# A change to a kernel

A Trainium2 kernel in raw Bass. Each change is traced through the code before it is run; then its result is given, and at the end why.

## The inputs

From the reference program:

~~~python
kernel_name = 'mk_macaron_d1_jaxref_r8_b4f904'
~~~

The reference program's inputs, by name, type and shape:

~~~text
L0_attn_u: float32 [8, 512, 128]
L0_attn_WA: float32 [128, 128]
L0_attn_WB: float32 [128, 128]
L0_attn_WAf: float32 [128, 128]
L0_attn_WBf: float32 [128, 128]
L0_attn_w1: float32 [1, 128]
L0_attn_w2: float32 [1, 128]
L0_attn_b: float32 [1]
L0_attn_Wc: float32 [1, 128]
L0_ffn_centroids: float32 [64, 128]
L0_ffn_expert_biases: float32 [64]
L0_ffn_Ws_up: float32 [128, 64]
L0_ffn_Ws_down: float32 [64, 128]
L0_ffn_W_up: float32 [64, 128, 64]
L0_ffn_W_down: float32 [64, 64, 128]
~~~

## The kernel

This version passes the check below. Parts that the changes do not touch are left out, as marked.

~~~python
from contextlib import ExitStack
import concourse.bass as bass
from concourse import mybir
B, T, D = 8, 512, 128
E, F, TOPK = 64, 64, 8
P = 128
NB = T // P
R = P // E
NJ = F // R
NT = NJ + 1
RING = 5
SLOTS = -(-NT // RING) * RING
LAG = RING + 1
GRING = LAG + 1
ORING = 4
NLOW = (NT // 2 + 1, NT // 2)
AW = D + 2
AS = 256
NPIECE = 4
JP = NJ // NPIECE
NSPLIT = 8
JS = NJ // NSPLIT
# ... lines 23 to 33 stand in the diff
NORM0 = ("stat0", "aggr0", "rstd0", "norm0")
AT_FIRST = {
    "x_t": 15, "x_copy": 15, "x_split": 29, "aff": 18, "sig": 21, "bias": 19, "max": 21, "take": 21,
    "gate": 21, "sum": 21, "inv": 28, "cw_t": 33, "cw_copy": 33,
    "stat0": (7, 8), "aggr0": 8, "rstd0": 9, "norm0": (11, 12),
# ... lines 39 to 45 stand in the diff
    "gate": 30, "sum": 30, "inv": 34,
    "y_t": 5, "x1": 6, "stat1": (7, 7), "aggr1": 8, "rstd1": 8, "norm1": (9, 10), "xu": 11, "u_t": 14,
    "u_copy": 14, "attn": 17, "tanh": 18, "gamma": 16, "x2": (19, 19),
    "stat2": (20, 21), "aggr2": 21, "rstd2": 22, "norm2": (23, 23),
    "y": 2, "mix": 2,
    "stat0": (11, 12), "aggr0": 13, "rstd0": 13, "norm0": (15, 16),
    "keep": 26,
}
AT_THIRD = {
    "x_t": 4, "x_copy": 4, "x_split": 5, "aff": 7, "sig": 9, "bias": 8, "max": 9, "take": 9,
    "gate": 9, "sum": 9, "inv": 15, "cw_t": 19, "cw_copy": 19,
# ... lines 57 to 59 left out
    "late": 3,
}
AT_STEADY_A = {
    "x_t": 6, "x_copy": 6, "x_split": 9, "aff": 10, "sig": 13, "bias": 11, "max": 13, "take": 13,
    "gate": 13, "sum": 13, "inv": 21, "cw_t": 26, "cw_copy": 26,
# ... lines 65 to 68 left out
AT_STEADY_B = {
    "x_t": 1, "x_copy": 1, "x_split": 3, "aff": 6, "sig": 8, "bias": 7, "max": 8, "take": 8,
    "gate": 8, "sum": 8, "inv": 15, "cw_t": 19, "cw_copy": 19,
# ... lines 72 to 88 left out
def over_phases(eng, phase):
# ... lines 90 to 96 left out
    at = {k: v for k, v in AT_STEADY_A.items() if k not in NORM0}
    phase(Phase(2 * c - 1, 1, at, norm2=c - 1, post=c - 2, prep=(c, 2, c - 1), keep=c - 1))
    phase(Phase(2 * c, 0, AT_MID_PREP, mid=c, norm2=c, prep=(c, 2, c)))
    phase(Phase(2 * c + 1, 1, AT_LAST, post=c - 1, keep=c))
def build(nc, x, ident_in, cent_t, ebias, ws_up, ws_down, w_up, w_down, wb, wb_t, wbf, wbf_t, w1, w2, b_in, out):
# ... lines 102 to 104 left out
    with ctx:
        def sb(name, shape, dt=fp32):
            return ctx.enter_context(nc.sbuf_tensor(name, shape, dt))
        def sem(name):
            return ctx.enter_context(nc.semaphore(name))
        wu_raw, wd_raw = sb("wu_raw", [P, NJ, P]), sb("wd_raw", [P, NJ, P])
        wu_hi, wu_lo = sb("wu_hi", [P, NJ, P], fp32r), sb("wu_lo", [P, NJ, P], fp32r)
        wd_hi, wd_lo = sb("wd_hi", [P, NJ, P], fp32r), sb("wd_lo", [P, NJ, P], fp32r)
        SU, SD = 0, P
        A1, A2 = SD + D, SD + D + AW
        I1, I2 = A2 + AW, A2 + 2 * AW
        SW = I2 + AW
        sm_raw = sb("sm_raw", [P, SW])
        sm_hi, sm_lo = sb("sm_hi", [P, A1], fp32r), sb("sm_lo", [P, A1], fp32r)
        ce_raw = sb("ce_raw", [P, E])
        wb_sb, wbf_sb = sb("wb_sb", [P, P]), sb("wbf_sb", [P, P])
        ident = sb("ident", [P, P])
# ... lines 122 to 127 stand in the diff
        cw = [sb(f"cw{q}", [P, T]) for q in range(2)]
        gated = sb("gated", [P, ORING, T])
        g_hi, g_lo = sb("g_hi", [P, GRING, T], fp32r), sb("g_lo", [P, GRING, T], fp32r)
        x_in, x_res = sb("x_in", [P, NB, D]), sb("x_res", [P, NB, D])
        x1, x2, x2_kept = sb("x1", [P, NB, D]), sb("x2", [P, NB, D]), sb("x2_kept", [P, NB, D])
        out_sb = sb("out_sb", [P, NB, D])
        normed = [sb(f"normed{k}", [P, NB, D]) for k in range(3)]
        xu = sb("xu", [P, NB, D])
        y_sb = sb("y_sb", [P, T])
        stats = [sb(f"stats{k}", [P, NB, 6]) for k in range(3)]
        mv = [sb(f"mv{k}", [P, NB, 2]) for k in range(3)]
        var_eps = [sb(f"var_eps{k}", [P, NB]) for k in range(3)]
        rstd = [sb(f"rstd{k}", [P, NB]) for k in range(3)]
        th, gamma = sb("th", [P, NB]), sb("gamma", [P, NB])
        u_mid = sb("u_mid", [P, T + 2])
        e0, e1 = sb("e0", [P, P]), sb("e1", [P, P])
        zeros_r = sb("zeros_r", [P, P], fp32r)
        sig, biased, taken = sb("sig", [P, NB, E]), sb("biased", [P, NB, E]), sb("taken", [P, NB, E])
        top = sb("top", [P, NB, TOPK])
        w_sel, w_dup = sb("w_sel", [P, NB, E + 1]), sb("w_dup", [P, NB, E, R])
        w_sum, w_inv = sb("w_sum", [P, NB]), sb("w_inv", [P, NB])
        up = [ctx.enter_context(nc.psum_tensor(f"up{i}", [P, T], fp32)) for i in range(RING)]
        y_ps = ctx.enter_context(nc.psum_tensor("y_ps", [P, T], fp32))
        side = ctx.enter_context(nc.psum_tensor("side", [P, 2 * T], fp32))
        side0, side1 = side[:, 0:T], side[:, T:2 * T]
        att = side[:, :].rearrange("p (n c) -> p n c", c=AS)
        aff = side1.rearrange("p (n d) -> p n d", n=NB)[:, :, 0:E]
        side_rows = [s.rearrange("p (n d) -> p n d", n=NB) for s in (side0, side1)]
        small_in = [sem(f"small_in{i}") for i in range(4)]
# ... lines 157 to 162 stand in the diff
        wu_lo_done = sem("wu_lo_done")
        up_done, silu_done, gate_done, hi_done = (sem(s) for s in ("up_done", "silu_done", "gate_done", "hi_done"))
        lo_done = [sem("lo_done_vector"), sem("lo_done_pool")]
        down_done, y_copied, y_turned = sem("down_done"), sem("y_copied"), sem("y_turned")
        x_in_done, x_res_done, out_stored = sem("x_in_done"), sem("x_res_done"), sem("out_stored")
        stat_done, mv_done = [sem(f"stat_done{k}") for k in range(3)], [sem(f"mv_done{k}") for k in range(3)]
        eps_done, rstd_done = [sem(f"eps_done{k}") for k in range(3)], [sem(f"rstd_done{k}") for k in range(3)]
        norm_done = [sem(f"norm_done{k}") for k in range(3)]
        def pair(name):
            return [sem(f"{name}{q}") for q in range(2)]
        x_turned, x_copied, x_hi_done, x_lo_done = pair("x_turned"), pair("x_copied"), pair("x_hi_done"), pair("x_lo_done")
        aff_done, half_tanh_done = pair("aff_done"), pair("half_tanh_done")
        sig_done, bias_done, top_done, taken_done = pair("sig_done"), pair("bias_done"), pair("top_done"), pair("taken_done")
        sel_done, sum_done, inv_done = pair("sel_done"), pair("sum_done"), pair("inv_done")
        first_dup_done = sem("first_dup_done")
        dup_done, cw_turned, cw_done = pair("dup_done"), pair("cw_turned"), pair("cw_done")
        x1_done, xu_done, u_turned, u_copied = (sem(s) for s in ("x1_done", "xu_done", "u_turned", "u_copied"))
        att_done, tanh_done, gamma_done, mix_done = (sem(s) for s in ("att_done", "tanh_done", "gamma_done", "mix_done"))
        x2_done, kept_done, out_done = sem("x2_done"), sem("kept_done"), sem("out_done")
        held, power_set = sem("held"), sem("power_set")
        norm_from = [x_in, x1, x2]
# ... lines 184 to 189 left out
        def halves(ph, name, t):
            at = ph.at.get(name, ())
            blocks = [n for h, a in enumerate(at) if a == t for n in range(h * NB // 2, (h + 1) * NB // 2)]
            return blocks, bool(blocks) and blocks[-1] == NB - 1
        def half(h, n):
            return slice(h * n // 2, (h + 1) * n // 2)
# ... lines 196 to 199 left out
        def rows(ap, n):
            return ap[:, n * P:(n + 1) * P]
        spread_operands = (w_dup[:, :, :, :], w_sel[:, :, 0:E].unsqueeze(3).to_broadcast([P, NB, E, R]),
                           w_inv[:, :].unsqueeze(2).unsqueeze(3).to_broadcast([P, NB, E, R]))
        block = ctx.enter_context(nc.Block())
        @block.sync
        def _(sp):
            def rows_of(dram, c):
                return dram[bass.ds(c, 1), :, :].rearrange("o (n p) d -> p (o n) d", p=P)
            def load_x(c, wait=True):
                if wait:
                    sp.wait_ge(norm_done[0], c)
                sp.dma_start(x_in[:, :, :], rows_of(x, c)).then_inc(x_in_done, 16)
            def load_res(c, wait=True):
                if wait:
                    sp.wait_ge(x1_done, c)
                sp.dma_start(x_res[:, :, :], rows_of(x, c)).then_inc(x_res_done, 16)
            def store(c):
                sp.wait_ge(out_done, c + 1)
                sp.dma_start(rows_of(out, c), out_sb[:, :, :]).then_inc(out_stored, 16)
            def load_pieces(i):
                js = slice(i * JP, (i + 1) * JP)
# ... lines 222 to 236 stand in the diff
            sp.wait_ge(consts_set, 1)
# ... lines 238 to 243 stand in the diff
            load_pieces(3)
            load_res(0, wait=False)
            load_x(2)
            load_res(1)
            with sp.Fori(2, B - 1) as c:
                load_x(c + 1)
                store(c - 2)
                sp.wait_ge(out_stored, 16 * (c - 1))
                load_res(c)
            store(B - 3)
            sp.wait_ge(out_stored, 16 * (B - 2))
            load_res(B - 1)
            store(B - 2)
            for h in range(2):
                sp.wait_ge(out_done, B + h)
                sp.dma_start(rows_of(out, B - 1)[:, half(h, NB), :], out_sb[:, half(h, NB), :]).then_inc(out_stored, 16)
            sp.wait_ge(out_stored, 16 * (B + 1))
        @block.gpsimd
        def _(pool):
            def rstd_of(k, c):
                hold(pool, mv_done[k], c + 1)
                nc.gpsimd.tensor_scalar_add(var_eps[k][:, :], mv[k][:, :, 1], LN_EPS).then_inc(eps_done[k], 1)
                pool.wait_ge(eps_done[k], c + 1)
                nc.gpsimd.tensor_tensor(rstd[k][:, :], var_eps[k][:, :], neg_half[:, :], ALU.pow).then_inc(rstd_done[k], 1)
            def x_split(q, n):
                hold(pool, x_copied[q], n + 1)
                nc.gpsimd.tensor_copy(x_hi[q][:, :], x_raw[:, :]).then_inc(x_hi_done[q], 1)
                pool.wait_ge(x_hi_done[q], n + 1)
                nc.gpsimd.tensor_tensor(x_lo[q][:, :], x_raw[:, :], x_hi[q][:, :].bitcast(fp32),
                                        ALU.subtract).then_inc(x_lo_done[q], 1)
            def low_part(ph, t):
                i = t % GRING
                pool.wait_ge(hi_done, NT * ph.p + t + 1)
                nc.gpsimd.tensor_tensor(g_lo[:, i, :], gated[:, t // 2 % ORING, :], g_hi[:, i, :].bitcast(fp32),
                                        ALU.subtract).then_inc(lo_done[1], 1)
            def split_up(i):
                js = slice(i * JS, (i + 1) * JS)
                pool.wait_ge(wu_hi_done, i + 1)
                nc.gpsimd.tensor_tensor(wu_lo[:, js, :], wu_raw[:, js, :], wu_hi[:, js, :].bitcast(fp32),
                                        ALU.subtract).then_inc(wu_lo_done, 1)
            def split_down(i):
                js = slice(i * JS, (i + 1) * JS)
                pool.wait_ge(wd_hi_done, i + 1)
# ... lines 287 to 293 stand in the diff
                for t in range(SLOTS):
                    if (t - 1) % 2 and 0 < t <= NT:
                        low_part(ph, t - 1)
                    if ph.at.get("mix") == t:
                        mix_weights()
                    if t in ph.at.get("wu_lo", ()):
                        split_up(ph.at["wu_lo"].index(t))
                    if t in ph.at.get("wd_lo", ())[VW:]:
                        split_down(ph.at["wd_lo"].index(t))
                    for k, c in ((0, ph.norm0), (1, ph.mid), (2, ph.mid)):
                        if ph.at.get(f"rstd{k}") == t:
                            rstd_of(k, c)
                    if ph.at.get("xu") == t:
                        pool.wait_ge(norm_done[1], ph.mid + 1)
                        nc.gpsimd.tensor_tensor(xu[:, :, :], x1[:, :, :], normed[1][:, :, :], ALU.add).then_inc(xu_done, 1)
                    if ph.at.get("gamma") == t:
                        hold(pool, tanh_done, ph.mid + 1)
                        nc.gpsimd.tensor_scalar(gamma[:, :], th[:, :], 0.5, 0.5, ALU.mult, ALU.add).then_inc(gamma_done, 1)
                    if ph.at.get("keep") == t:
                        if ph.post is not None:
                            pool.wait_ge(out_done, ph.post + 1)
                        hold(pool, x2_done, ph.keep + 1)
                        nc.gpsimd.tensor_copy(x2_kept[:, :, :], x2[:, :, :]).then_inc(kept_done, 1)
                    if ph.at.get("x_split") == t:
                        x_split(1 - ph.q, ph.prep[0])
            nc.gpsimd.memset(neg_half[:, :], -0.5).then_inc(power_set, 1)
            pool.wait_ge(power_set, 1)
# ... lines 321 to 328 stand in the diff
            def x_copy(q, n):
                act.wait_ge(x_turned[q], n + 1)
                nc.scalar.copy(x_raw[:, :], side1).then_inc(x_copied[q], 1)
            def sigmoid(q, n):
                act.wait_ge(bias_done[q], n + 1)
                nc.scalar.activation(sig[:, :, :], aff, ACT.Tanh, scale=0.5).then_inc(half_tanh_done[q], 1)
                act.wait_ge(half_tanh_done[q], n + 1)
                nc.scalar.activation(sig[:, :, :], sig[:, :, :], ACT.Copy, bias=1.0).then_inc(sig_done[q], 1)
            def cw_copy(q, n):
                act.wait_ge(cw_turned[q], n + 1)
                nc.scalar.copy(cw[q][:, :], side0).then_inc(cw_done[q], 1)
            def silu(ph, t):
                i = t % RING
                act.wait_ge(up_done, NT * ph.p + t + 1)
                nc.scalar.activation(up[i][:, :], up[i][:, :], ACT.Silu).then_inc(silu_done, 1)
            def high_part(ph, t):
                if t > 0:
                    act.wait_ge(gate_done, NJ * ph.p + t)
                else:
                    act.wait_ge(silu_done, NT * ph.p + t + 1)
                src = gated[:, t // 2 % ORING, :] if t % 2 else up[t % RING][:, :]
                nc.scalar.copy(g_hi[:, t % GRING, :], src).then_inc(hi_done, 1)
            def y_copy(p):
                act.wait_ge(down_done, NT * p)
                act.wait_ge(y_turned, p - 1)
                nc.scalar.copy(y_sb[:, :], y_ps[:, :]).then_inc(y_copied, 1)
            def u_copy(c):
                act.wait_ge(u_turned, c + 1)
                nc.scalar.copy(u_mid[:, 1:T], side1[:, 1:T])
                nc.scalar.copy(e0[:, 0:1], side1[:, 0:1])
# ... lines 359 to 373 stand in the diff
                    if t in ph.at.get("wu_hi", ()):
                        split_up(ph.at["wu_hi"].index(t))
                    if t in ph.at.get("wd_hi", ()):
                        split_down(ph.at["wd_hi"].index(t))
                    if ph.at.get("y") == t:
                        y_copy(ph.p)
                    if ph.at.get("x_copy") == t:
                        x_copy(1 - ph.q, ph.prep[0])
                    if ph.at.get("sig") == t:
                        sigmoid(1 - ph.q, ph.prep[0])
                    if ph.at.get("cw_copy") == t:
                        cw_copy(1 - ph.q, ph.prep[0])
                    if ph.at.get("u_copy") == t:
                        u_copy(ph.mid)
                    if ph.at.get("tanh") == t:
                        act.wait_ge(att_done, ph.mid + 1)
                        nc.scalar.activation(th[:, :].unsqueeze(2), att[:, :, D:D + 1], ACT.Tanh, bias=b_half[:, :],
                                             scale=0.5).then_inc(tanh_done, 1)
            def split_up(i):
                js = slice(i * JS, (i + 1) * JS)
                act.wait_ge(wu_in[i * NPIECE // NSPLIT], 16)
                nc.scalar.copy(wu_hi[:, js, :], wu_raw[:, js, :]).then_inc(wu_hi_done, 1)
            def split_down(i):
# ... lines 397 to 414 stand in the diff
                act.wait_ge(y_turned, 2 * B - 1)
                nc.scalar.copy(y_sb[:, half(h, T)], y_ps[:, half(h, T)]).then_inc(y_copied, 1)
        @block.vector
        def _(dve):
            def stat(k, c, blocks=range(NB), last=True):
                if k == 0:
                    dve.wait_ge(x_in_done, 16 * (c + 1))
                else:
                    dve.wait_ge(norm_from_done[k], c + 1)
                for n in blocks:
                    made = nc.vector.bn_stats(stats[k][:, n, :], norm_from[k][:, n, :])
                if last:
                    made.then_inc(stat_done[k], 1)
            def aggr(k, c):
                hold(dve, stat_done[k], c + 1)
                for n in range(NB):
                    last = nc.vector.bn_aggr(mv[k][:, n, :], stats[k][:, n, :])
                last.then_inc(mv_done[k], 1)
            def norm(k, c, blocks=range(NB), last=True, part=None):
                dve.wait_ge(rstd_done[k], c + 1)
                for n in blocks:
                    made = nc.vector.tensor_scalar(normed[k][:, n, :], norm_from[k][:, n, :], mv[k][:, n, 0:1],
                                                   rstd[k][:, n:n + 1], ALU.subtract, ALU.mult)
                if last:
                    made.then_inc(norm_done[k], 1)
                elif part is not None:
                    made.then_inc(part, 1)
            def add_bias(q, n):
                dve.wait_ge(aff_done[q], n + 1)
                nc.vector.tensor_tensor(biased[:, :, :], aff, bias_b[:, :].unsqueeze(1).to_broadcast([P, NB, E]),
                                        ALU.add).then_inc(bias_done[q], 1)
            def find_top(q, n):
                hold(dve, bias_done[q], n + 1)
                for m in range(NB):
                    last = nc.vector.max(top[:, m, :], biased[:, m, :])
                last.then_inc(top_done[q], 1)
            def take_top(q, n):
                hold(dve, top_done[q], n + 1)
                for m in range(NB):
                    last = nc.vector.match_replace(taken[:, m, :], top[:, m, :], biased[:, m, :], TAKEN)
                last.then_inc(taken_done[q], 1)
            def select(q, n):
                dve.wait_ge(sig_done[q], n + 1)
                dve.wait_ge(taken_done[q], n + 1)
                nc.vector.scalar_tensor_tensor(w_sel[:, :, 0:E], taken[:, :, :], TAKEN, sig[:, :, :],
                                               ALU.is_equal, ALU.mult).then_inc(sel_done[q], 1)
# ... lines 461 to 466 left out
            def spread(q, n):
                dve.wait_ge(inv_done[q], n + 1)
                nc.vector.tensor_tensor(*spread_operands, ALU.mult).then_inc(dup_done[q], 1)
            def gate(ph, t):
                i = t % RING
                dve.wait_ge(silu_done, NT * ph.p + t + 1)
                nc.vector.tensor_tensor(gated[:, t // 2 % ORING, :] if t % 2 else up[i][:, :], up[i][:, :], cw[ph.q][:, :],
                                        ALU.mult).then_inc(gate_done, 1)
            def low_part(ph, t):
                i = t % GRING
                ps, lo = (slice(0, P), g_lo) if t > 0 else (slice(F, P), g_hi)
                dve.wait_ge(hi_done, NT * ph.p + t + 1)
                nc.vector.tensor_tensor(lo[ps, i, :], up[t % RING][ps, :], g_hi[ps, i, :].bitcast(fp32),
                                        ALU.subtract).then_inc(lo_done[0], 1)
            def split_low(lo, raw, hi, i, made, done):
                js = slice(i * JS, (i + 1) * JS)
                dve.wait_ge(made, i + 1)
                nc.vector.tensor_tensor(lo[:, js, :], raw[:, js, :], hi[:, js, :].bitcast(fp32),
                                        ALU.subtract).then_inc(done, 1)
            def last_sum(p, c):
                dve.wait_ge(y_turned, p)
                dve.wait_ge(kept_done, c + 1)
                nc.vector.scalar_tensor_tensor(out_sb[:, :, :], side_rows[0], 0.5, x2_kept[:, :, :],
                                               ALU.mult, ALU.add).then_inc(out_done, 1)
            def phase(ph):
                q = 1 - ph.q
                n = ph.prep[0] if ph.prep else None
                for t in range(SLOTS):
                    if t == 1:
                        low_part(ph, 0)
                        dve.wait_ge(cw_done[ph.q], ph.use + 1)
# ... lines 498 to 503 left out
                    if ph.at.get("v_copy") == t:
                        dve.wait_ge(small_in[2], 80)
                        nc.vector.tensor_scalar_mul(b_half[:, :], b_col[:, :], 0.5).then_inc(half_b_done, 1)
                        dve.wait_ge(v_done, 1)
                        nc.vector.tensor_copy(sm_raw[:, A1 + D:A1 + AW], side0[:, 256:258]).then_inc(v_copied, 1)
                        nc.vector.tensor_copy(sm_raw[:, A2 + D:A2 + AW], side0[:, 258:260]).then_inc(v_copied, 1)
                    for k, c in ((0, ph.norm0), (1, ph.mid), (2, ph.mid)):
                        blocks, last = halves(ph, f"stat{k}", t)
# ... lines 512 to 515 left out
                        blocks, last = halves(ph, f"norm{k}", t)
# ... lines 517 to 522 left out
                    if ph.at.get("x1") == t:
                        dve.wait_ge(y_turned, ph.p)
                        dve.wait_ge(x_res_done, 16 * (ph.mid + 1))
                        nc.vector.scalar_tensor_tensor(x1[:, :, :], side_rows[0], 0.5, x_res[:, :, :],
                                                       ALU.mult, ALU.add).then_inc(x1_done, 1)
                    blocks, last = halves(ph, "x2", t)
                    if blocks:
# ... lines 530 to 532 left out
                        for m in blocks:
                            made = nc.vector.scalar_tensor_tensor(x2[:, m, :], att[:, m, 0:D], gamma[:, m:m + 1], xu[:, m, :],
                                                                  ALU.mult, ALU.add)
                        if last:
                            made.then_inc(x2_done, 1)
                    if ph.at.get("out") == t:
                        last_sum(ph.p, ph.post)
            nc.vector.memset(sm_raw[:, I1:I1 + AW], 0.0)
            nc.vector.memset(sm_raw[:, I2 + D:I2 + AW], 0.0)
            nc.vector.memset(u_mid[:, 0:1], 0.0)
            nc.vector.memset(u_mid[:, T:T + 2], 0.0)
            nc.vector.memset(g_hi[:, 0, :].bitcast(fp32), 0.0)
            nc.vector.memset(zeros_r[:, :].bitcast(fp32), 0.0)
            for edge in (e0, e1):
                last = nc.vector.memset(edge[:, :], 0.0)
# ... lines 548 to 568 stand in the diff
            dve.wait_ge(kept_done, B)
            for h in range(2):
                dve.wait_ge(y_turned, 2 * B + h)
                nc.vector.scalar_tensor_tensor(out_sb[:, half(h, NB), :], side_rows[h][:, half(h, NB), :], 0.5,
                                               x2_kept[:, half(h, NB), :], ALU.mult, ALU.add).then_inc(out_done, 1)
        @block.tensor
        def _(pe):
            def keep_busy(n, o, a, b):
                for _ in range(n):
                    nc.tensor.matmul(o, a, b, start=True, stop=True)
            def split_product(o, a, b, start, stop):
                nc.tensor.matmul(o, a[0], b[0], start=start, stop=False)
                nc.tensor.matmul(o, a[0], b[1], start=False, stop=False)
                return nc.tensor.matmul(o, a[1], b[0], start=False, stop=stop)
            def small(a, b):
                return sm_hi[:, a:b], sm_lo[:, a:b]
            def turn(dst, src):
                for n in range(NB):
                    last = nc.tensor.transpose(rows(dst, n), src(n), ident[:, :])
                return last
# ... lines 589 to 605 stand in the diff
            def attention(c):
                pe.wait_ge(u_copied, c + 1)
                pe.wait_ge(mix_done, 1)
                for m in range(NB):
                    o, a = att[:, m, 0:AW], m * P
                    edge = m in (0, NB - 1)
                    nc.tensor.matmul(o, u_mid[:, a:a + P], sm_raw[:, A1:A1 + AW], start=True, stop=False)
                    last = nc.tensor.matmul(o, u_mid[:, a + 1:a + 1 + P], sm_raw[:, A2:A2 + AW], start=False, stop=not edge)
                    if m == 0:
                        last = nc.tensor.matmul(o, e0[:, :], sm_raw[:, I1:I1 + AW], start=False, stop=True)
                    if m == NB - 1:
                        last = nc.tensor.matmul(o, e1[:, :], sm_raw[:, I2:I2 + AW], start=False, stop=True)
                last.then_inc(att_done, 1)
# ... lines 619 to 625 stand in the diff
                i = t % GRING
                if t > 0:
                    last = split_product(y_ps[:, :], (wd_hi[:, t - 1, :], wd_lo[:, t - 1, :]), (g_hi[:, i, :], g_lo[:, i, :]),
                                         False, t == NT - 1)
                else:
                    nc.tensor.matmul(y_ps[:, :], sm_hi[:, SD:SD + D], g_hi[:, i, :], start=True, stop=False)
                    last = nc.tensor.matmul(y_ps[:, :], sm_lo[:, SD:SD + D], g_hi[:, i, :], start=False, stop=False)
                last.then_inc(down_done, 1)
# ... lines 634 to 639 left out
            def phase(ph):
                q = 1 - ph.q
                for t in range(SLOTS):
                    if ph.first and t > LAG and (t - LAG - 1) % JS == 0 and t - LAG < NT:
                        i = (t - LAG - 1) // JS
                        pe.wait_ge(wd_lo_done[i >= VW], i + 1 - VW * (i >= VW))
                    if before(t - LAG)[1] < NT and not (ph.first and t < LAG):
                        if t == LAG:
                            pe.wait_ge(y_copied, ph.p)
                        down_product(ph, t - LAG)
                    if ph.first and 0 < t < NT and (t - 1) % JS == 0:
                        i = (t - 1) // JS
                        pe.wait_ge(wu_lo_done, i + 1)
                    if ph.first and t == 0:
                        pe.wait_ge(sm_lo_done, 1)
# ... lines 655 to 668 stand in the diff
                        pe.wait_ge(cw_done[0], 1)
                        nc.tensor.matmul(side0[:, 256:258], wb_sb[:, :], sm_raw[:, I1 + D:I1 + AW], start=True, stop=True)
                        nc.tensor.matmul(side0[:, 258:260], wbf_sb[:, :], sm_raw[:, I2 + D:I2 + AW], start=True, stop=True).then_inc(v_done, 1)
                    if ph.at.get("x_t") == t:
                        turn_x(q, *ph.prep)
                    if ph.at.get("aff") == t:
                        affinities(q, ph.prep[0])
                    if ph.at.get("y_t") == t:
                        if ph.steady_a:
                            pe.wait_ge(x2_done, ph.norm2 + 1)
                        else:
                            pe.wait_ge(cw_done[ph.q], ph.use + 1)
                        turn_y(ph.p)
                    if ph.at.get("cw_t") == t:
                        if ph.steady_a:
                            pe.wait_ge(out_done, ph.post + 1)
                        if ph.first:
                            pe.wait_ge(v_copied, 2)
                        turn_cw(q, ph.prep[0])
                    if ph.at.get("u_t") == t:
                        if ph.steady_b:
                            pe.wait_ge(sig_done[q], ph.prep[0] + 1)
                        pe.wait_ge(norm_done[1], ph.mid + 1)
                        turn(side1, lambda m: normed[1][:, m, :]).then_inc(u_turned, 1)
                    if ph.at.get("attn") == t:
                        if ph.steady_b:
                            pe.wait_ge(cw_done[q], ph.prep[0] + 1)
# ... lines 696 to 712 stand in the diff
            pe.wait_ge(out_done, B - 1)
            for h in range(2):
                pe.wait_ge(y_copied, 2 * B + h)
                for m in range(h * NB // 2, (h + 1) * NB // 2):
                    last = nc.tensor.transpose(rows((side0, side1)[h], m), rows(y_sb, m), ident[:, :])
                last.then_inc(y_turned, 1)
def kernel(L0_attn_u, L0_attn_WA, L0_attn_WB, L0_attn_WAf, L0_attn_WBf, L0_attn_w1, L0_attn_w2, L0_attn_b, L0_attn_Wc,
           L0_ffn_centroids, L0_ffn_expert_biases, L0_ffn_Ws_up, L0_ffn_Ws_down, L0_ffn_W_up, L0_ffn_W_down):
# ... lines 721 to 726 left out
    w_up = np.asarray(L0_ffn_W_up).reshape(E, D, NJ, R).transpose(1, 2, 0, 3).reshape(D, NJ, P)
    w_down = np.asarray(L0_ffn_W_down).reshape(E, NJ, R, D).transpose(0, 2, 1, 3).reshape(P, NJ, D)
    arrays = {
        "x": lay(L0_attn_u), "ident": np.eye(P, dtype=np.float32), "cent_t": lay(np.asarray(L0_ffn_centroids).T),
        "ebias": lay(L0_ffn_expert_biases), "ws_up": lay(L0_ffn_Ws_up), "ws_down": lay(L0_ffn_Ws_down),
        "w_up": lay(w_up), "w_down": lay(w_down), "wb": lay(WB), "wb_t": lay(WB.T), "wbf": lay(WBf), "wbf_t": lay(WBf.T),
        "w1": lay(np.asarray(L0_attn_w1).reshape(D, 1)), "w2": lay(np.asarray(L0_attn_w2).reshape(D, 1)),
# ... lines 734 to 737 left out
    out = nc.dram_tensor("out_0", (B, T, D), mybir.dt.float32, kind="ExternalOutput").ap()
# ... lines 739 to 741 left out
~~~

## The check

Each version is built for the chip and then run in the instruction-level simulator with its race detector on. The run must end, and the outputs must be finite and agree with the reference within bounds. A version can fail by a data race, a semaphore race, a deadlock, NaN or inf, wrong values, a read of memory that it has not written, or a refusal by the build. The simulator fills memory that was never written with NaN and refuses most reads of bytes that still belong to an earlier tile.

## Change 1, to the kernel above

~~~diff
--- before.py
+++ after.py
@@ -23,11 +23,12 @@
 VW = 3
 LN_EPS = 1e-5
 SUM_EPS = 2 * 1e-8
-WARM_START, WARM_ROWS, WARM_ROUTE = 12, 3, 3
+WARM_START, WARM_ROWS = 8, 1
 TAKEN = -3.0e38
 class Phase:
     def __init__(self, p, q, at, prep=None, norm0=None, mid=None, norm2=None, keep=None, post=None, first=False, use=None):
         self.p, self.q, self.at, self.first, self.late = p, q, at, first, at.get("late")
+        self.late_act = at.get("late_act", self.late)
         self.use = p // 2 if isinstance(p, int) else use
         self.steady_a, self.steady_b = prep is not None and post is not None, prep is not None and mid is not None and norm2 is None
         self.prep, self.norm0, self.mid, self.norm2, self.keep, self.post = prep, norm0, mid, norm2, keep, post
@@ -39,7 +40,7 @@
     "v": 11, "v_copy": 14, "wu_hi": (None, None, 2, 5, 8, 12, 16, 20),
     "wu_lo": (None, None, 5, 7, 11, 15, 19, 23), "wd_hi": (None, 3, 6, 10, 14, 18, 22, 24),
     "wd_lo": (None, 5, 9, 13, 17, 21, 25, 27),
-    "late": 3,
+    "late": 2, "late_act": 1,
 }
 AT_SECOND = {
     "x_t": 27, "x_copy": 27, "x_split": 28, "aff": 29, "sig": 30, "bias": 29, "max": 30, "take": 30,
@@ -122,6 +123,7 @@
         bias_b = sb("bias_b", [P, E])
         b_col, b_half = sb("b_col", [P, 1]), sb("b_half", [P, 1])
         neg_half = sb("neg_half", [P, NB])
+        neg_mean, half_rstd = sb("neg_mean", [P, NB]), sb("half_rstd", [P, NB])
         x_raw = sb("x_raw", [P, T])
         x_hi = [sb(f"x_hi{q}", [P, T], fp32r) for q in range(2)]
         x_lo = [sb(f"x_lo{q}", [P, T], fp32r) for q in range(2)]
@@ -157,6 +159,8 @@
         wu_in, wd_in = [sem(f"wu_in{i}") for i in range(NPIECE)], [sem(f"wd_in{i}") for i in range(NPIECE)]
         consts_set, v_done, sm_hi_done, sm_lo_done = (sem(s) for s in ("consts_set", "v_done", "sm_hi_done", "sm_lo_done"))
         half_normed, half_turned = sem("half_normed"), sem("half_turned")
+        route_in, neg_mean_done, half_copied, half_rstd_done = (sem(n) for n in ("route_in", "neg_mean_done", "half_copied", "half_rstd_done"))
+        first_scaled, first_cw_half = sem("first_scaled"), sem("first_cw_half")
         v_copied, half_b_done = sem("v_copied"), sem("half_b_done")
         wu_hi_done, wd_hi_done = sem("wu_hi_done"), sem("wd_hi_done")
         wd_lo_done = [sem("wd_lo_done_vector"), sem("wd_lo_done_pool")]
@@ -222,15 +226,9 @@
                 sp.dma_start(wu_raw[:, js, :], w_up[:, js, :]).then_inc(wu_in[i], 16)
                 sp.dma_start(wd_raw[:, js, :], w_down[:, js, :]).then_inc(wd_in[i], 16)
             load_x(0, wait=False)
-            sp.dma_start(ce_raw[:, :], cent_t).then_inc(small_in[0], 16)
             sp.dma_start(ident[:, :], ident_in).then_inc(small_in[0], 16)
-            sp.dma_start(bias_b[:, :], ebias.partition_broadcast(P)).then_inc(small_in[0], 16)
-            for h in range(2):
-                sp.dma_start(sm_raw[:, SU + h * F:SU + (h + 1) * F], ws_up).then_inc(small_in[1], 16)
-                sp.dma_start(sm_raw[h * F:(h + 1) * F, SD:SD + D], ws_down).then_inc(small_in[1], 16)
             load_pieces(0)
             load_pieces(1)
-            load_x(1)
             sp.dma_start(wb_sb[:, :], wb).then_inc(small_in[2], 16)
             sp.dma_start(wbf_sb[:, :], wbf).then_inc(small_in[2], 16)
             sp.dma_start(b_col[:, :], b_in.partition_broadcast(P)).then_inc(small_in[2], 16)
@@ -238,6 +236,7 @@
             sp.dma_start(sm_raw[:, I1 + D:I1 + D + 1], w1).then_inc(small_in[2], 16)
             sp.dma_start(sm_raw[:, I2 + D:I2 + D + 1], w2).then_inc(small_in[2], 16)
             load_pieces(2)
+            load_x(1)
             sp.dma_start(sm_raw[:, A1:A1 + D], wb_t).then_inc(small_in[3], 16)
             sp.dma_start(sm_raw[:, A2:A2 + D], wbf_t).then_inc(small_in[3], 16)
             sp.dma_start(sm_raw[:, I2:I2 + D], ident_in).then_inc(small_in[3], 16)
@@ -287,7 +286,7 @@
                 nc.gpsimd.tensor_tensor(wd_lo[:, js, :], wd_raw[:, js, :], wd_hi[:, js, :].bitcast(fp32),
                                         ALU.subtract).then_inc(wd_lo_done[1], 1)
             def mix_weights():
-                pool.wait_ge(small_in[0], 48)
+                pool.wait_ge(small_in[0], 16)
                 pool.wait_ge(small_in[3], 48)
                 nc.gpsimd.tensor_tensor(sm_raw[:, A1:A1 + D], sm_raw[:, A1:A1 + D], ident[:, :], ALU.subtract).then_inc(mix_done, 1)
             def phase(ph):
@@ -321,8 +320,11 @@
             rstd_of(0, 0)
             pool.wait_ge(sm_hi_done, 1)
             nc.gpsimd.tensor_tensor(sm_lo[:, :], sm_raw[:, 0:A1], sm_hi[:, :].bitcast(fp32), ALU.subtract).then_inc(sm_lo_done, 1)
-            split_up(0)
-            split_up(1)
+            for i in range(2):
+                js = slice(i * JS, (i + 1) * JS)
+                pool.wait_ge(wu_in[0], 16)
+                nc.gpsimd.tensor_copy(wu_hi[:, js, :], wu_raw[:, js, :]).then_inc(wu_hi_done, 1)
+                split_up(i)
             over_phases(pool, phase)
         @block.scalar
         def _(act):
@@ -359,15 +361,21 @@
                 nc.scalar.copy(e1[:, P - 1:P], side1[:, T - 1:T]).then_inc(u_copied, 1)
             def phase(ph):
                 if ph.late is not None:
-                    for t in range(ph.late + 1):
+                    for t in range(ph.late_act + 1):
                         silu(ph, t)
                         if t == 1:
                             high_part(ph, 0)
-                    cw_copy(ph.q, ph.use)
+                    if ph.first:
+                        act.wait_ge(first_cw_half, 1)
+                        nc.scalar.copy(cw[0][:, half(0, T)], side0[:, half(0, T)])
+                        act.wait_ge(cw_turned[0], 1)
+                        nc.scalar.copy(cw[0][:, half(1, T)], side1[:, half(1, T)]).then_inc(cw_done[0], 1)
+                    else:
+                        cw_copy(ph.q, ph.use)
                     if not ph.first:
                         y_copy(ph.p)
                 for t in range(SLOTS):
-                    if t < NT and (ph.late is None or t > ph.late):
+                    if t < NT and (ph.late is None or t > ph.late_act):
                         silu(ph, t)
                     if t <= NT and t > (ph.late is not None):
                         high_part(ph, t - 1)
@@ -397,18 +405,36 @@
                 js = slice(i * JS, (i + 1) * JS)
                 act.wait_ge(wd_in[i * NPIECE // NSPLIT], 16)
                 nc.scalar.copy(wd_hi[:, js, :], wd_raw[:, js, :]).then_inc(wd_hi_done, 1)
+            nc.scalar.dma_start(ce_raw[:, :], cent_t).then_inc(route_in, 16)
+            nc.scalar.dma_start(bias_b[:, :], ebias.partition_broadcast(P)).then_inc(route_in, 16)
+            for h in range(2):
+                nc.scalar.dma_start(sm_raw[:, SU + h * F:SU + (h + 1) * F], ws_up).then_inc(small_in[1], 16)
+                nc.scalar.dma_start(sm_raw[h * F:(h + 1) * F, SD:SD + D], ws_down).then_inc(small_in[1], 16)
             act.wait_ge(power_set, 1)
             nc.scalar.activation(th[:, :], neg_half[:, :], ACT.Silu)
+            act.wait_ge(neg_mean_done, 1)
+            for m in range(NB):
+                made = nc.scalar.activation(normed[0][:, m, :], x_in[:, m, :], ACT.Identity, bias=neg_mean[:, m:m + 1])
+                if m == NB // 2 - 1:
+                    made.then_inc(half_normed, 1)
+            made.then_inc(norm_done[0], 1)
             act.wait_ge(small_in[1], 64)
             nc.scalar.copy(sm_hi[:, :], sm_raw[:, 0:A1]).then_inc(sm_hi_done, 1)
-            act.wait_ge(half_turned, 1)
-            nc.scalar.copy(x_raw[:, half(0, T)], side0[:, half(0, T)])
+            act.wait_ge(norm_done[0], 1)
+            act.wait_ge(rstd_done[0], 1)
+            for m in range(NB):
+                made = nc.scalar.activation(normed[1][:, m, :], normed[0][:, m, :], ACT.Copy, scale=rstd[0][:, m:m + 1])
+            made.then_inc(first_scaled, 1)
             act.wait_ge(x_turned[0], 1)
-            nc.scalar.copy(x_raw[:, half(1, T)], side1[:, half(1, T)]).then_inc(x_copied[0], 1)
-            split_up(0)
-            split_up(1)
+            nc.scalar.copy(x_hi[0][:, :], up[RING - 1][:, :]).then_inc(x_hi_done[0], 1)
+            act.wait_ge(bias_done[0], 1)
+            act.wait_ge(half_rstd_done, 1)
+            for m in range(NB):
+                made = nc.scalar.activation(sig[:, m, :], aff[:, m, :], ACT.Tanh, scale=half_rstd[:, m:m + 1])
+            made.then_inc(half_tanh_done[0], 1)
+            act.wait_ge(half_tanh_done[0], 1)
+            nc.scalar.activation(sig[:, :, :], sig[:, :, :], ACT.Copy, bias=1.0).then_inc(sig_done[0], 1)
             split_down(0)
-            sigmoid(0, 0)
             over_phases(act, phase)
             for h in range(2):
                 act.wait_ge(down_done, 2 * B * NT)
@@ -548,21 +574,29 @@
             last.then_inc(consts_set, 1)
             stat(0, 0)
             aggr(0, 0)
+            dve.wait_ge(mv_done[0], 1)
+            nc.vector.tensor_scalar_mul(neg_mean[:, :], mv[0][:, :, 0], -1.0).then_inc(neg_mean_done, 1)
             nc.vector.memset(w_sel[:, :, E:E + 1], SUM_EPS)
-            norm(0, 0, range(0, NB // 2), False, half_normed)
-            norm(0, 0, range(NB // 2, NB))
-            dve.wait_ge(x_copied[0], 1)
-            nc.vector.tensor_copy(x_hi[0][:, :], x_raw[:, :]).then_inc(x_hi_done[0], 1)
-            dve.wait_ge(x_hi_done[0], 1)
-            nc.vector.tensor_tensor(x_lo[0][:, :], x_raw[:, :], x_hi[0][:, :].bitcast(fp32), ALU.subtract).then_inc(x_lo_done[0], 1)
-            add_bias(0, 0)
+            for h in range(2):
+                dve.wait_ge(half_turned, h + 1)
+                nc.vector.tensor_copy(x_raw[:, half(h, T)], up[2 + h][:, half(h, T)]).then_inc((half_copied, x_copied[0])[h], 1)
+            dve.wait_ge(rstd_done[0], 1)
+            nc.vector.tensor_scalar_mul(half_rstd[:, :], rstd[0][:, :], 0.5).then_inc(half_rstd_done, 1)
+            dve.wait_ge(aff_done[0], 1)
+            for m in range(NB):
+                made = nc.vector.scalar_tensor_tensor(biased[:, m, :], aff[:, m, :], rstd[0][:, m:m + 1], bias_b[:, :],
+                                                      ALU.mult, ALU.add)
+            made.then_inc(bias_done[0], 1)
             find_top(0, 0)
             take_top(0, 0)
+            dve.wait_ge(x_hi_done[0], 1)
+            nc.vector.tensor_tensor(x_lo[0][:, :], up[RING - 1][:, :], x_hi[0][:, :].bitcast(fp32), ALU.subtract).then_inc(x_lo_done[0], 1)
             select(0, 0)
             sum_up(0, 0)
             invert(0, 0)
             dve.wait_ge(inv_done[0], 1)
-            nc.vector.tensor_tensor(*spread_operands, ALU.mult).then_inc(first_dup_done, 1)
+            for h in range(2):
+                nc.vector.tensor_tensor(*(o[:, half(h, NB), :, :] for o in spread_operands), ALU.mult).then_inc(first_dup_done, 1)
             split_low(wd_lo, wd_raw, wd_hi, 0, wd_hi_done, wd_lo_done[0])
             over_phases(dve, phase)
             dve.wait_ge(out_stored, 16 * (B - 1))
@@ -589,17 +623,25 @@
             def turn_x(q, n, k, c):
                 pe.wait_ge(norm_done[k], c + 1)
                 turn(side1, lambda m: normed[k][:, m, :]).then_inc(x_turned[q], 1)
+            def affinity_blocks(q, blocks):
+                for m in blocks:
+                    last = nc.tensor.matmul(aff[:, m, :], rows(x_raw, m), ce_raw[:, :], start=True, stop=True)
+                return last
             def affinities(q, n):
                 pe.wait_ge(x_copied[q], n + 1)
-                for m in range(NB):
-                    last = nc.tensor.matmul(aff[:, m, :], rows(x_raw, m), ce_raw[:, :], start=True, stop=True)
-                last.then_inc(aff_done[q], 1)
+                affinity_blocks(q, range(NB)).then_inc(aff_done[q], 1)
             def turn_cw(q, n, first=False):
+                def block(m):
+                    return w_dup[:, m, :, :].rearrange("p e r -> p (e r)")
                 if first:
-                    pe.wait_ge(first_dup_done, 1)
+                    for h in range(2):
+                        pe.wait_ge(first_dup_done, h + 1)
+                        for m in range(h * NB // 2, (h + 1) * NB // 2):
+                            last = nc.tensor.transpose(rows((side0, side1)[h], m), block(m), ident[:, :])
+                        last.then_inc((first_cw_half, cw_turned[0])[h], 1)
                 else:
                     pe.wait_ge(dup_done[q], n + 1 - (q == 0))
-                turn(side0, lambda m: w_dup[:, m, :, :].rearrange("p e r -> p (e r)")).then_inc(cw_turned[q], 1)
+                    turn(side0, block).then_inc(cw_turned[q], 1)
             def turn_y(p):
                 pe.wait_ge(y_copied, p)
                 turn(side0, lambda m: rows(y_sb, m)).then_inc(y_turned, 1)
@@ -619,7 +661,13 @@
             def up_product(ph, t):
                 q, o = ph.q, up[t % RING]
                 w = (wu_hi[:, t - 1, :], wu_lo[:, t - 1, :]) if t > 0 else small(SU, SU + P)
-                split_product(o[:, :], w, (x_hi[q][:, :], x_lo[q][:, :]), True, True).then_inc(up_done, 1)
+                if ph.first and t == 0:
+                    nc.tensor.matmul(o[:, :], w[0], x_hi[q][:, :], start=True, stop=False)
+                    nc.tensor.matmul(o[:, :], w[1], x_hi[q][:, :], start=False, stop=False)
+                    pe.wait_ge(x_lo_done[q], 1)
+                    nc.tensor.matmul(o[:, :], w[0], x_lo[q][:, :], start=False, stop=True).then_inc(up_done, 1)
+                else:
+                    split_product(o[:, :], w, (x_hi[q][:, :], x_lo[q][:, :]), True, True).then_inc(up_done, 1)
             def down_product(ph, t):
                 made, t = low_count(ph, t), before(t)[1]
                 pe.wait_ge(lo_done[t % 2], made)
@@ -655,14 +703,15 @@
                     if ph.first and t == NJ:
                         pe.wait_ge(small_in[3], 48)
                     if t == 0:
-                        pe.wait_ge(x_lo_done[ph.q], ph.use + 1)
+                        if ph.first:
+                            pe.wait_ge(x_hi_done[0], 1)
+                        else:
+                            pe.wait_ge(x_lo_done[ph.q], ph.use + 1)
                     if t < NT and before(t - RING)[1] < NT and not (ph.first and t < RING):
                         free_bank(ph, t - RING)
                     if t < NT:
                         up_product(ph, t)
                     if ph.late == t:
-                        if ph.first:
-                            keep_busy(WARM_ROUTE, side0, wu_hi[:, 0, :], wu_hi[:, 0:NB, :])
                         turn_cw(ph.q, ph.use, ph.first)
                     if ph.at.get("v") == t:
                         pe.wait_ge(small_in[2], 80)
@@ -696,17 +745,23 @@
                         attention(ph.mid)
             pe.wait_ge(consts_set, 1)
             keep_busy(WARM_START, y_ps[:, :], zeros_r[:, :], g_hi[:, 0, :])
-            pe.wait_ge(small_in[0], 48)
+            pe.wait_ge(small_in[0], 16)
             for h in range(2):
                 if h == 0:
                     pe.wait_ge(half_normed, 1)
                 else:
                     pe.wait_ge(norm_done[0], 1)
                 for m in range(h * NB // 2, (h + 1) * NB // 2):
-                    last = nc.tensor.transpose(rows((side0, side1)[h], m), normed[0][:, m, :], ident[:, :])
-                last.then_inc(half_turned if h == 0 else x_turned[0], 1)
+                    last = nc.tensor.transpose(rows(up[2 + h], m), normed[0][:, m, :], ident[:, :])
+                last.then_inc(half_turned, 1)
+            pe.wait_ge(route_in, 32)
+            pe.wait_ge(half_copied, 1)
+            affinity_blocks(0, range(0, NB // 2))
+            pe.wait_ge(x_copied[0], 1)
+            affinity_blocks(0, range(NB // 2, NB)).then_inc(aff_done[0], 1)
+            pe.wait_ge(first_scaled, 1)
+            turn(up[RING - 1], lambda m: normed[1][:, m, :]).then_inc(x_turned[0], 1)
             keep_busy(WARM_ROWS, y_ps[:, :], zeros_r[:, :], g_hi[:, 0, :])
-            affinities(0, 0)
             over_phases(pe, phase)
             for t in range(SLOTS - LAG, NT):
                 down_product(Phase(2 * B - 1, 1, {}), t)
~~~

### Trace

1. The hunks in order.
 - Constants: `WARM_START, WARM_ROWS = 8, 1`, no `WARM_ROUTE`; `Phase.late_act`; first phase `"late": 2, "late_act": 1`.
 - New SBUF `neg_mean`, `half_rstd`; new semaphores `route_in`, `neg_mean_done`, `half_copied`, `half_rstd_done`, `first_scaled`, `first_cw_half`.
 - SP: `ce_raw`, `bias_b`, `ws_up`, `ws_down` loads move to the ACT queue; `load_x(1)` moves down.
 - Pool: `mix_weights` waits 16; Pool itself makes `wu_hi` pieces 0 and 1 and increments `wu_hi_done`.
 - ACT: centres and scales input 0 (`normed[0]`, `normed[1]`), makes `x_hi[0]` from `up[4]`, tanh with `half_rstd`, cw copy in halves.
 - DVE: `neg_mean`, copies `up[2]`/`up[3]` to `x_raw`, biased with rstd, `x_lo` from `up[4]`, spread in halves.
 - PE: transposes into `up[2]`, `up[3]`, `up[4]`; affinities in halves; `turn_cw` first in side0/side1; `up_product` 0 waits `x_lo_done` late.

2. Is the algebra still right? `normed[0]` holds x - mean, with x_raw its transpose, so aff is unscaled per token. `biased` uses `rstd[0][:, m:m + 1]` as the scalar on aff, whose partitions are tokens. The tanh uses 0.5*rstd. `x_hi`/`x_lo` come from the transpose of `normed[1]`, which is scaled. Values agree.

3. Who orders the moved loads? `ce_raw` and `bias_b` carry `route_in`; PE waits the full 32 before the first affinity, and DVE reads `bias_b` after `aff_done`, so it inherits that. `small_in[1]` still sums to 4*16 = 64, which ACT waits for. `small_in[0]` now counts only ident, and both printed waits are 16. `load_x(1)` waits `norm_done[0] >= 1`, which ACT raises after its last read of `x_in`; DVE's statistics came earlier through `neg_mean_done`.

4. PSUM banks at the start. PE writes `up[2]` columns 0:256, then `up[3]` columns 256:512; DVE reads each after `half_turned` 1 and 2. The banks differ, so PE on `up[3]` beside DVE on `up[2]` is allowed. `up[4]` is read by ACT after `x_turned[0]`, then by DVE after `x_hi_done[0]`. PE next writes `up[2]` at t=2 and `up[4]` at t=4, both behind `pe.wait_ge(x_lo_done[q], 1)` in product 0. aff in side1 is read by DVE, then by ACT after `bias_done[0]`. The second cw half goes to side1 only after `first_dup_done` 2, which follows `sig_done`. Each pair is ordered.

5. Are the operands legal? ACT Identity with a [P,1] bias, Copy and Tanh with a [P,1] scale: the Trainium skill's ScalarE page allows scale and bias as per-partition pointers. The DVE instructions added take at most one tensor from PSUM (aff with `bias_b`, `up[4]` with `x_hi`). Pool's new copy is SBUF to SBUF. The spread slices have four dimensions on all three operands.

6. Can the first phase deadlock with the new lateness? PE t=0 waits `sm_lo_done` and `x_hi_done[0]`, issues two products, waits `x_lo_done[0]`. DVE makes x_lo after `take_top`, which needs only aff, rstd and `x_hi_done`, all made before PE's phase. ACT does silu 0 and 1, `high_part(0)`, then waits `first_cw_half`. PE reaches `turn_cw` at t=2 after product 2, into a bank nobody holds. `first_dup_done` comes from DVE after `sig_done`, which ACT raised before its phase. No cycle. Then `cw_done[0]` is 1, and PE's "v" at t=11 waits it before side0 is reused; `x_t` at 15 follows in side1.

7. Which semaphores change an incrementing engine and now have two? `norm_done[0]`: ACT for 1, DVE for 2; DVE's second norm needs `load_x(1)`, which waits for 1, so this is ordered. `x_copied[0]`: DVE for 1, ACT later, after PE has waited for 1 and turned another input. `x_hi_done[0]`: ACT for 1, Pool later, behind a later `x_copied[0]`. `wu_hi_done`: Pool for pieces 0 and 1, ACT for pieces 2 to 7. The last needs its own trace.

8. Pool's order: copy of piece 0 raises `wu_hi_done` to 1; `pool.wait_ge(wu_hi_done, i + 1)` waits 1; the subtract raises `wu_lo_done` to 1; copy of piece 1 raises `wu_hi_done` to 2; wait for 2; subtract raises `wu_lo_done` to 2. The same printed wait was sound before, since ACT alone made all increments in order.
 ACT's first increment is `split_up(2)` at t=2, from `"wu_hi": (None, None, 2, 5, ...)`, after `wu_in[2 * NPIECE // NSPLIT]` = `wu_in[1]`, a DMA.
 Does anything hold that increment behind Pool's wait for 2?

9. ACT's predecessors before that: silu(0), silu(1), `high_part(0)`, cw halves, silu(2), `high_part(1)`. silu(2) waits `up_done >= 3`. PE's product 1 waits `wu_lo_done >= 1`, since at t=1 with JS = 4, i = 0. Products 2, 3 and 4 carry no wait on it; the wait for 2 is at t=5. So ACT at t=2 is ordered after Pool's piece 0, and not after its piece 1. `high_part(1)` waits `gate_done >= 1`, from DVE's gate, which depends on `silu_done` and `cw_done`. `cw_done` depends on PE's `turn_cw` and DVE's routing chain, and DVE's only Pool inputs printed there are `rstd_done[0]`. Pool's `low_part(1)` lies after both splits, and PE first needs Pool's `lo_done[1]` in down products, from t=6 on. None of these binds Pool's piece 1.

10. Consequence: the value can go 1 (Pool piece 0), 2 (ACT piece 2), with Pool's copy of piece 1 still under way. Pool's wait for 2 is then met by ACT's increment. The subtract for piece 1 could start on a `wu_hi` that is not yet complete; the Trainium skill's GPSIMD page says consecutive Pool instructions are no barrier without a semaphore. On a likely timing Pool finishes long before, since the routing chain delays ACT, so values would be right; the order is still not established by any wait. Later, `wu_hi_done >= 3` at Pool's t=5 does mean ACT's piece 2: ACT's piece 3, at t=5, follows silu(5), hence PE's product 5 and its wait for `wu_lo_done >= 2`, hence Pool's piece 1.

11. Remaining places. `wd_hi_done` is still ACT only, with DVE waiting 1. `normed[1]` is next written by DVE after `x_hi_done[0]`, past PE's turn. `rstd[0]` is rewritten by Pool after `mv_done[0]` 2, past DVE's waits on `sig_done`, hence past ACT's reads. `g_hi` and `zeros_r` for `keep_busy` are as before.

12. Weighing. The left-out lines hold `hold`, `invert` and gate placement; nothing printed suggests they order ACT behind Pool's second piece. Data accesses, banks and deadlock close. The one open place is `wu_hi_done`, incremented by Pool and ACT without an order between ACT's piece-2 increment and Pool's wait for 2. A race detector on semaphores should report it on any timing. The forecast is a semaphore race.

Verdict before the run: it fails with a semaphore race (chance of passing: 14 in 100).

### Result

The version failed with a semaphore race.

~~~text
SemaphoreRace: Activation (I-664) increments semaphore 126:wu_hi_done from 2 to 3 and is not ordered after Pool (I-141)'s wait for it >= 2, which can be met by Pool (I-139) (incremented it to 2) and also by this update: on hardware the wait may pass after either.
~~~

## Why change 1 failed

Another version passed the same check. Against the failing version:

~~~diff
--- before.py
+++ after.py
@@ -160,7 +160,7 @@
         consts_set, v_done, sm_hi_done, sm_lo_done = (sem(s) for s in ("consts_set", "v_done", "sm_hi_done", "sm_lo_done"))
         half_normed, half_turned = sem("half_normed"), sem("half_turned")
         route_in, neg_mean_done, half_copied, half_rstd_done = (sem(n) for n in ("route_in", "neg_mean_done", "half_copied", "half_rstd_done"))
-        first_scaled, first_cw_half = sem("first_scaled"), sem("first_cw_half")
+        first_scaled, first_cw_half, first_hi_done = sem("first_scaled"), sem("first_cw_half"), sem("first_hi_done")
         v_copied, half_b_done = sem("v_copied"), sem("half_b_done")
         wu_hi_done, wd_hi_done = sem("wu_hi_done"), sem("wd_hi_done")
         wd_lo_done = [sem("wd_lo_done_vector"), sem("wd_lo_done_pool")]
@@ -277,7 +277,10 @@
                                         ALU.subtract).then_inc(lo_done[1], 1)
             def split_up(i):
                 js = slice(i * JS, (i + 1) * JS)
-                pool.wait_ge(wu_hi_done, i + 1)
+                if i < 2:
+                    pool.wait_ge(first_hi_done, i + 1)
+                else:
+                    pool.wait_ge(wu_hi_done, i - 1)
                 nc.gpsimd.tensor_tensor(wu_lo[:, js, :], wu_raw[:, js, :], wu_hi[:, js, :].bitcast(fp32),
                                         ALU.subtract).then_inc(wu_lo_done, 1)
             def split_down(i):
@@ -323,7 +326,7 @@
             for i in range(2):
                 js = slice(i * JS, (i + 1) * JS)
                 pool.wait_ge(wu_in[0], 16)
-                nc.gpsimd.tensor_copy(wu_hi[:, js, :], wu_raw[:, js, :]).then_inc(wu_hi_done, 1)
+                nc.gpsimd.tensor_copy(wu_hi[:, js, :], wu_raw[:, js, :]).then_inc(first_hi_done, 1)
                 split_up(i)
             over_phases(pool, phase)
         @block.scalar
~~~

Pool now makes pieces 0 and 1 and raises `wu_hi_done` twice. ACT raises the same semaphore for piece 2, through `split_up` at t=2 of the first phase. Pool's `pool.wait_ge(wu_hi_done, i + 1)` for piece 1 wants 2. The message names it: Pool I-139 took the count to 2, Pool I-141 waits for 2, and Activation I-664 raises 2 to 3 unordered after that wait.

ACT's `silu(2)` waits `up_done` 3. Product 1 waits `wu_lo_done` 1, and the wait for 2 comes only at t=5. So ACT follows Pool's piece 0, not piece 1, and the count could go 1 by Pool, 2 by ACT. The deciding rule, from the message: a wait must not be meetable by an increment that is ordered after neither the wait nor the increments that it counts. Before the change ACT alone raised the semaphore, in piece order.

The repair gives Pool's copies `first_hi_done` and leaves `wu_hi_done` to ACT, with `wu_hi_done, i - 1` so that piece 2 waits 1. This cures the fault. Harm on a chip is unclear: the GPSIMD page describes stale reads of partitions that a different core wrote, while this copy and subtract cover the same partitions, so each core reads its own share (not run).

The trace in hindsight. Steps 8 to 10 decided it: two engines on `wu_hi_done`, then `wu_lo_done` 1 and 2 needed at t=1 and t=5, with ACT's increment at t=2. The pair foreseen is the pair in the message.

Step 9 is false in "PE first needs Pool's `lo_done[1]` in down products, from t=6 on": slot 6 is down product 0, on `lo_done[0]`, so `lo_done[1]` is first needed at slot 7, taking the unseen `before` to return its argument there. The conclusion stands.

Step 10 leaves out that the page's hazard concerns a different core, so it supports no stale read here. Step 12 relied on left-out lines adding no order; the message settles that doubt. No second fault was named.

To carry over. When work that raises a counting semaphore is shared out to a second engine, check for every wait on it whether the other engine's next increment is ordered after that wait or after the increments that the wait counts; if neither, give each engine its own semaphore and recount the thresholds.
